# A change to a kernel

A Trainium2 kernel in raw Bass. Each change is traced through the code before it is run; then its result is given, and at the end why.

## The inputs

The reference program's inputs, by name, type and shape:

~~~text
L0_attn_x: float32 [1, 4096, 256]
L0_attn_ln_gamma: float32 [256]
L0_attn_ln_beta: float32 [256]
L0_attn_W_up: float32 [256, 256]
L0_attn_b_up: float32 [256]
L0_attn_conv_w: float32 [128, 1, 3]
L0_attn_conv_b: float32 [128]
L0_attn_W_delta: float32 [128, 128]
L0_attn_b_delta: float32 [128]
L0_attn_W_B: float32 [128, 64]
L0_attn_W_C: float32 [128, 64]
L0_attn_A_log: float32 [128, 64]
L0_attn_D: float32 [128]
L0_attn_W_down: float32 [128, 256]
L0_attn_b_down: float32 [256]
L0_ffn_gate: float32 [256, 8]
L0_ffn_experts_w1: float32 [8, 256, 1024]
L0_ffn_experts_w2: float32 [8, 1024, 256]
L0_ffn_experts_w3: float32 [8, 256, 1024]
~~~

## The kernel

This version passes the check below. Parts that the changes do not touch are left out, as marked.

~~~python
from contextlib import ExitStack
import numpy as np
import concourse.bass as bass
from concourse import mybir
P = 128
T, D, E, I, N = 4096, 256, 8, 1024, 64
NT = T // P
CH = 512
NC = T // CH
TC = CH // P
PAIRS = P // 2
QUADS = PAIRS // 4
PAIR_COUNT = NC * PAIRS
SLOT = P
FULL = 2 * T // SLOT
TILES = FULL + E - 1
KS = I // P
STEPS = KS // 2
SW = 2 * SLOT
WROW = 2 * 2 * P + D
BLOCKS = 2 * NT
BATCH = 4
BATCHES = BLOCKS // BATCH
TR = 4
H_RING, P_RING, B_RING, D_RING = 8, 8, 2, 4
EARLY_SETS, SETS = 3, 7
YH_RING = 6
# ... lines 28 to 37 stand in the diff
                  right=("pairs", 20),
                  exp=("delta", 2), ln=("delta", 3),
                  less=("delta", 4), sum=("delta", 5), round=("delta", 10), low=("delta", 11), store=("delta", 13),
                  stack=("delta", 17))
WORK_PARTS = dict(sum=4, conv=3, add=2, tanh=2, sigmoid=2)
BIAS_AT = 61
TURNING = 22
AGAIN_AT = (NC - 1) * PAIRS + 10
def turns_by_pair():
# ... lines 47 to 53 stand in the diff
        for j in range(STEPS):
            by_pair[first + STEP_PAIR[form][j]].append(("step", i, j))
            by_pair[first + OUT_PAIR[form][j]].append(("out", i, j))
    def next_free(s):
        return next(p for p in range(s, PAIR_COUNT) if sum(LOAD_OF[kind] for kind, i, j in by_pair[p]) <= 2)
    for c in range(NC):
        if c > 0:
            at = PAIRS * c + 6
            for h in range(2):
                at = next_free(at)
                by_pair[at].append(("down", c - 1, h))
        if c + 1 < NC:
# ... lines 66 to 73 left out
PAIR_OF = {t: s for s, here in enumerate(BY_PAIR) for t in here}
RESULTS_AT = min(PAIR_OF[("out", TILES - 1, STEPS - 1)] + 8, PAIR_COUNT - 1)
TURNS = [t for here in BY_PAIR for t in here if t[0] != "out"]
NUMBER = {t: i for i, t in enumerate(TURNS)}
def work_by_pair():
    work = [[] for _ in range(PAIR_COUNT)]
    for c in range(1, NC):
        for name, (kind, after) in WORK_AFTER.items():
            for r in range(WORK_PARTS.get(name, 1)):
                first = PAIRS * (c - 1) if kind == "pairs" else PAIR_OF[(kind, c, 0)]
                work[first + after + r].append((name, c, r))
    return work
WORK = work_by_pair()
def mamba_and_experts(nc, x, gam, bet, w_up, b_up, conv_w, conv_b, w_dl, b_dl, w_b2, w_c2, a_log,
                      dvec, w_dn, b_dn, gate, w_all, c_ident, c_upper, c_pick, c_win, c_first,
                      c_start, c_token, out):
    with ExitStack() as ctx:
        def sb(name, shape, dt=F32):
            return ctx.enter_context(nc.sbuf_tensor(name, shape, dt))
        def sem(name):
            return ctx.enter_context(nc.semaphore(name))
# ... lines 95 to 98 left out
        xn = sb("xn", [P, NT, D])
# ... lines 100 to 133 left out
        quarter = sb("quarter", [P, 4])
        rs2 = sb("rs2", [P, NT])
        route = sb("route", [P, 8, NT])
        row_i = sb("row_i", [P, TILES], I32)
        new_i = sb("new_i", [P, TILES], I32)
        live_i = sb("live_i", [P, TILES], I32)
        wup = hid[:, 0:2, :]
        upper, cpick = hid[:, 2, 0:P], hid[:, 2, P:P + 32]
        ones, first, start, token = (hid[:, 3, a:b] for a, b in ((0, P), (P, P + E), (P + E, P + E + TILES),
                                                                 (P + E + TILES, P + E + TILES + NT)))
        gsb = hid[:, 3, 2 * P - 2 * E:2 * P].rearrange("p (h e) -> p h e", h=2)
        w_in = ue[:, :, 0:P]
# ... lines 146 to 151 stand in the diff
        h_ring, p_ring = ring[:, 0:H_RING, :], ring[:, H_RING:H_RING + P_RING, :]
        b_ring = ring[:, H_RING + P_RING:H_RING + P_RING + B_RING, :]
        dl_ring = ring[:, H_RING + P_RING + B_RING:H_RING + P_RING + B_RING + D_RING, :]
        stat = ring[:, 14, 0:6 * NT].rearrange("p (n k) -> p n k", k=6)
        mv = ring[:, 14, 192:192 + 2 * NT].rearrange("p (n k) -> p n k", k=2)
        rs, ve, root, ve2, root2 = (ring[:, 14, 256 + NT * k:256 + NT * (k + 1)] for k in range(5))
        def small(k, n=NT * E):
            return ring[:, 16 + k // 2, (k % 2) * 256:(k % 2) * 256 + n]
        def columns(b):
            return (xg, o_sb)[b % 2][:, :, :].rearrange("p s c -> p (s c)").rearrange("p (n c) -> p n c", c=P)
        def hots(b):
            home = ring[:, 8 + 2 * (b % 2):10 + 2 * (b % 2), :].rearrange("p a t -> p (a t)")
# ... lines 164 to 188 left out
        banks = [ctx.enter_context(nc.psum_tensor(f"bank{i}", [P, 512], F32)) for i in range(8)]
        a_bank, du_bank, y_bank = banks[0:2], banks[2:4], banks[4]
        gu_bank, o_bank = banks[5:7], banks[7]
        def last_bank(c, h):
            return banks[2 * (c % 2) + h]
        def bank_of(turn):
            return gu_bank[NUMBER[turn] % 2]
        def product_bank(c, kind):
            return bank_of((kind, c, 0)) if c else banks[7]
        def half_banks(c):
            return banks[2:4] if c % 2 == 0 else gu_bank
        s_x = [sem(f"s_x{i}") for i in range(4)]
        s_first, s_cst, s_ones, s_mask, s_pick, s_xst = (sem(k) for k in ("s_first", "s_cst", "s_ones", "s_mask", "s_pick", "s_xst"))
        s_setup, s_aneg, s_norm1, s_yh, s_stat, s_root = (sem(k) for k in ("s_setup", "s_aneg", "s_norm1", "s_yh", "s_stat", "s_root"))
        s_xtr, s_xev, s_ytr, s_yev = (sem(k) for k in ("s_xtr", "s_xev", "s_ytr", "s_yev"))
        s_lr, s_lrev, s_logit, s_lcopy, s_lback = (sem(k) for k in ("s_lr", "s_lrev", "s_logit", "s_lcopy", "s_lback"))
        s_rt, s_rex, s_rex2, s_cnt, s_slot, s_table = (sem(k) for k in ("s_rt", "s_rex", "s_rex2", "s_cnt", "s_slot", "s_table"))
        s_equal, s_val, s_hot, s_perm, s_placed = (sem(k) for k in ("s_equal", "s_val", "s_hot", "s_perm", "s_placed"))
        s_gatew, s_tapset = sem("s_gatew"), sem("s_tapset")
        s_cv, s_cvs, s_taps, s_first_sum, s_tanh, s_sig, s_u, s_sr = (sem(k) for k in ("s_cv", "s_cvs", "s_taps", "s_first_sum", "s_tanh", "s_sig", "s_u", "s_sr"))
        s_dp, s_bc, s_bcev, s_sp, s_dlt, s_hi = (sem(k) for k in ("s_dp", "s_bc", "s_bcev", "s_sp", "s_dlt", "s_hi"))
# ... lines 210 to 212 left out
        s_sel, s_exp, s_bm, s_scan = (sem(k) for k in ("s_sel", "s_exp", "s_bm", "s_scan"))
# ... lines 214 to 232 left out
        def _(sp):
            sp.dma_start(ident[:, :], c_ident).then_inc(s_first, 16)
            sp.dma_start(gsb[:, :, :], gate.rearrange("(h p) e -> p h e", p=P)).then_inc(s_first, 16)
            sp.dma_start(token[:, :], c_token).then_inc(s_first, 16)
            sp.dma_start(cpick, c_pick).then_inc(s_first, 16)
            for q in range(4):
                sp.dma_start(xn[:, 8 * q:8 * q + 8, :],
                             x[0, 1024 * q:1024 * q + 1024, :].rearrange("(n p) c -> p n c", p=P)).then_inc(s_x[q], 16)
            for dst, src in ((upper, c_upper), (win[:, :], c_win.rearrange("(c n) w -> n c w", c=2)),
                             (first[:, :], c_first), (start[:, :], c_start),
# ... lines 243 to 248 left out
                sp.dma_start(dst, src).then_inc(s_cst, 16)
            for q in range(4):
                sp.wait_ge(s_norm1, 2 * q + 2)
                sp.dma_start(xn_d[1024 * q:1024 * q + 1024, :].rearrange("(n p) c -> p n c", p=P),
                             xn[:, 8 * q:8 * q + 8, :]).then_inc(s_xst, 16)
            def store_parts(c):
                sp.wait_ge(s_dlt, (c + 1) * KD)
                sp.dma_start(delta_d[:, cols(c)], stage("dlt")).then_inc(s_partd, 16)
                for n, name in enumerate(("hi", "lo")):
                    sp.dma_start(parts_d[n, :, cols(c)], stage(name)).then_inc(s_partd, 16)
            def load_stack(c):
                sp.wait_ge(s_partd, STORES * (c + 1))
                ge(sp, s_sel, PAIRS * (c - 1))
                for n in range(2):
                    sp.dma_start(stack[64 * n:64 * n + 64, c % 2, :, :].bitcast(F32),
                                 parts_d[n, :, cols(c)].rearrange("(j c) t -> c j t", c=64)).then_inc(s_stack[c % 2], 16)
            rows_at, is_new = {}, {}
            def load_weights(i, steps):
                if i not in rows_at:
                    rows_at[i] = sp.value_load(row_i[0:1, i:i + 1], min_val=0, max_val=(E - 1) * KS)
                    is_new[i] = sp.value_load(new_i[0:1, i:i + 1], min_val=0, max_val=1)
                slots = [2 * j + r for j in steps for r in range(2)]
                with sp.If(is_new[i] > 0):
                    for k in slots:
                        ge(sp, s_o, STEPS * (i - 1) + k // 2 + 1)
                        sp.dma_start(wring[:, k, :], w_all[bass.ds(rows_at[i] + k, 1), :, :].rearrange("a p c -> p (a c)")
                                     ).then_inc(s_w[k], 16)
                with sp.Else():
                    for k in slots:
                        ge(sp, s_o, STEPS * (i - 1) + k // 2 + 1)
                        sp.sem_inc(s_w[k], 16)
            def load_results(c):
                for m in range(2):
                    sp.dma_start(result_rows(c, m),
                                 results[m * T + c * CH:m * T + (c + 1) * CH, :].rearrange("(n p) c -> p n c", p=P)
# ... lines 284 to 289 stand in the diff
                    if name == "store":
# ... lines 291 to 300 stand in the diff
                if s == RESULTS_AT:
                    sp.wait_ge(s_o, STEPS * TILES)
                    sp.wait_ge(s_res, 16 * TILES)
                    for c in range(EARLY_SETS):
                        load_results(c)
                if s == AGAIN_AT:
                    sp.wait_ge(s_bm, (NC - 1) * PAIRS)
                    sp.wait_ge(s_hc, (NC - 1) * PAIRS)
                    sp.wait_ge(s_partd, STORES * NC)
                    sp.wait_ge(s_red, QUADS * (NC - 1) + 1)
                if s >= AGAIN_AT and (s - AGAIN_AT) % 5 == 0 and s < AGAIN_AT + 5 * NC:
                    c = (s - AGAIN_AT) // 5
                    sp.dma_start(x_again[c], x[0, cols(c), :].rearrange("(n p) c -> p n c", p=P)).then_inc(s_again, 16)
            sp.wait_ge(s_gated, NC)
            sp.wait_ge(s_carry, NC * QUADS)
            for c in range(EARLY_SETS, SETS):
                load_results(c)
            for c in range(NC):
                sp.wait_ge(s_fin, 2 * c + 2)
                sp.dma_start(out[0, cols(c), :].rearrange("(n p) c -> p n c", p=P), out_rows(c)).then_inc(s_st[c % 4], 16)
                if c + SETS < NC:
                    load_results(c + SETS)
            for k in range(4):
                sp.wait_ge(s_st[k], 16 * NC // 4)
# ... lines 325 to 335 stand in the diff
                pool.indirect_dma_start(xg[:, i % 2, :], None, xn_d,
                                        bass.IndirectOffsetOnAxis(source[:, i:i + 1], 0)).then_inc(s_xg, 16)
            def state_by_c(s):
                c = s // PAIRS
                if s % PAIRS == 0:
                    pool.wait_ge(s_bcev, 2 * c + 2)
                if s == 0:
                    pool.wait_ge(s_perm, BATCHES)
                pool.wait_ge(s_scan, s + 1)
                ge(pool, s_red, (s - P_RING) // 4 + 1)
                pool.tensor_tensor(p_ring[:, s % P_RING, :], h_ring[:, s % H_RING, :], of_chunk(c_rep, c, 2),
                                   ALU.mult).then_inc(s_hc, 1)
            def bias_rows(c):
                pool.wait_ge(s_xst, 16 * 4)
                rows = xn[:, c * TC:(c + 1) * TC, 0:D]
                pool.tensor_tensor(rows, rows, bdn[:, :].unsqueeze(1).broadcast_to([P, TC, D]), ALU.add).then_inc(s_bias, 1)
            def hidden(i, j):
                k = STEPS * i + j
# ... lines 354 to 361 left out
            def after_outs(here):
                for turn, i, k in here:
                    if turn == "out" and k == STEPS - 1:
                        scatter_results(i)
            def after_turns(here):
                for turn, i, k in here:
                    if turn == "rows" and i + 1 < TILES:
                        gather_rows(i + 1)
# ... lines 370 to 392 left out
                    pool.wait_ge(s_sp, KS_P * c + 6)
                    pool.tensor_tensor(stage("wm"), stage("wm"), stage("ex"), ALU.subtract).then_inc(s_dlt, 1)
                elif part == 2:
                    pool.wait_ge(s_dlt, base + 2)
                    pool.tensor_tensor(stage("dlt"), stage("dlt"), stage("wm"), ALU.subtract).then_inc(s_dlt, 1)
                else:
                    pool.wait_ge(s_dlt, base + 3)
                    pool.wait_ge(s_u, c + 1)
                    pool.tensor_tensor(stage("du"), stage("dlt"), stage("u"), ALU.mult).then_inc(s_dlt, 1)
            def low_part(c):
                pool.wait_ge(s_hi, c + 1)
# ... lines 404 to 425 stand in the diff
                    elif name == "silu":
                        silu_of_left(c)
                    elif name == "right":
                        gate_of_right(c)
                    elif name == "sum":
                        delta_sum(c, r)
                    elif name == "low":
                        low_part(c)
                if s % PAIRS == BIAS_AT:
                    bias_rows(s // PAIRS)
            state_by_c(PAIR_COUNT - 1)
# ... lines 437 to 442 left out
        def _(act):
            def pick_columns(part):
                chosen = cpick.rearrange("p (a c) -> p a c", c=2).unsqueeze(2).broadcast_to([P, QUADS, N, 2])
                return act.activation(pick[:, part * QUADS:(part + 1) * QUADS, :].rearrange("p a (n c) -> p a n c", c=2),
                                      chosen, ACT.Identity, scale=mask[:, part:part + 1])
# ... lines 448 to 450 left out
            def evict_x(c):
                act.wait_ge(s_xtr, c + 1)
                ge(act, s_logit, c - 1)
                for h in range(2):
                    ins = act.activation(colsT[c % 2][:, h, :], banks[2 * (c % 2) + h][:, :], ACT.Copy)
                ins.then_inc(s_xev, 1)
# ... lines 457 to 460 left out
            def make_taps():
                act.wait_ge(s_setup, 1)
                for tap in range(3):
                    act.activation(taps[:, tap, :], ident[:, :], ACT.Identity, scale=half[:, tap:tap + 1])
                act.activation(taps[:, 3, :], ident[:, :], ACT.Identity, scale=vec[:, 11:12]).then_inc(s_tapset, 1)
# ... lines 466 to 470 left out
            for c in range(NC):
                if c in roots:
                    first_root(roots[c])
                if c == 7:
                    act.wait_ge(s_stat, 35)
                    act.activation(root2, ve2, ACT.Sqrt).then_inc(s_root, 1)
                evict_x(c)
                if c:
                    evict_logits(c - 1)
                if c == 5:
                    make_taps()
# ... lines 482 to 488 stand in the diff
                if c < 2:
                    act.wait_ge(s_logit, NC - 1 + c)
                ge(act, s_lr, c - 1)
                for h in range(2):
                    ins = act.activation(colsT[c % 2][:, h, :], banks[h][:, :], ACT.Identity,
                                         bias=vec[:, 2 + h:3 + h], scale=vec[:, h:h + 1])
                ins.then_inc(s_yev, 1)
            def evict_halves(c):
                left, right = half_banks(c)
                act.wait_ge(s_lr, c + 1)
                act.activation(c_rep[:, c, 2:CH + 2], left[:, :], ACT.Identity, bias=vec[:, 4:5])
                if c < NC - 1:
                    act.activation(c_rep[:, c + 1, 0:2], left[:, CH - 2:CH], ACT.Identity, bias=vec[:, 4:5])
                act.activation(b_rep[:, cols(c)], right[:, :], ACT.Identity, bias=half[:, 4:5], scale=0.5).then_inc(s_lrev, 1)
            def evict_conv(c):
                act.wait_ge(s_cv, c + 1)
                act.activation(stage("cv"), product_bank(c, "conv")[:, :], ACT.Identity, bias=half[:, 3:4]).then_inc(s_cvs, 1)
            def tap_product(c, part):
                if part == 0:
                    act.wait_ge(s_partd, STORES * c)
                    act.wait_ge(s_lrev, c + 1)
                tap = 2 - part
                act.activation(stage(("cv", "thl", "thr")[part]), of_chunk(c_rep, c, tap), ACT.Identity,
                               bias=0.0 if part else half[:, 3:4], scale=half[:, tap:tap + 1]).then_inc(s_taps, 1)
# ... lines 513 to 518 left out
            def sigmoids(c, part):
                act.wait_ge(s_tanh, 2 * c + 1 + part)
                name = ("thl", "thr")[part]
                act.activation(stage(name), stage(name), ACT.Identity, bias=1.0).then_inc(s_sig, 1)
            def softplus(c, part):
# ... lines 524 to 527 left out
                elif part == 1:
                    act.wait_ge(s_sp, KS_P * c + 1)
                    act.activation(stage("ex"), stage("ex"), ACT.Exp, scale=-1.0).then_inc(s_sp, 1)
                elif part == 2:
                    act.wait_ge(s_sp, KS_P * c + 3)
                    act.activation(stage("wm"), stage("ex"), ACT.Identity, bias=1.0).then_inc(s_sp, 1)
                    act.activation(stage("ln"), stage("ex"), ACT.Ln, bias=1.0).then_inc(s_sp, 1)
                else:
                    act.wait_ge(s_sp, KS_P * c + 4)
                    act.activation(stage("wm"), stage("wm"), ACT.Identity, bias=-1.0).then_inc(s_sp, 1)
# ... lines 538 to 558 left out
            def tanh_and_up(i, j):
                k, bank = STEPS * i + j, bank_of(("step", i, j))
                act.wait_ge(s_gu, k + 1)
                ge(act, s_gt, k)
                act.activation(th[:, :], bank[:, 0:SW], ACT.Tanh, scale=0.5).then_inc(s_th, 1)
                ge(act, s_hid, k - 1)
                act.activation(ue[:, k % 2, :], bank[:, SW:2 * SW], ACT.Copy).then_inc(s_ue, 1)
            def evict_out(i):
                act.wait_ge(s_o, STEPS * (i + 1))
                if i == 0:
                    act.wait_ge(s_placed, 5)
                ge(act, s_res, 16 * i)
                act.activation(o_sb[:, i % 2, :], o_bank[:, 0:D], ACT.Identity, scale=weight[:, i:i + 1]).then_inc(s_oev, 1)
# ... lines 572 to 587 left out
            def outs(here):
                for turn, i, k in here:
                    if turn == "out" and k == STEPS - 1:
# ... lines 591 to 593 left out
            scale_rows(0)
            evict_logits(NC - 1)
            scale_rows(1)
            evict_columns(0)
            scale_rows(2)
            act.activation(a_neg[:, :], a_neg[:, :], ACT.Exp).then_inc(s_aneg, 1)
            evict_halves(0)
            evict_columns(1)
            evict_conv(0)
            for part in range(2):
                tanhs(0, part)
            for part in range(2):
                sigmoids(0, part)
            act.wait_ge(s_rex, 1)
            act.activation(small(4, NT), small(3, NT), ACT.Exp).then_inc(s_rex2, 1)
            evict_halves(1)
            evict_columns(2)
            scale_rows(3)
            softplus(0, 0)
            softplus(0, 1)
# ... lines 614 to 631 stand in the diff
                load_delta(s)
            for s in range(PAIR_COUNT):
                if s + D_RING - 1 < PAIR_COUNT:
                    load_delta(s + D_RING - 1)
                act.wait_ge(s_dl[s % D_RING], 16 * (s // D_RING + 1))
                ge(act, s_scan, s - 1)
                act.activation(a_bank[s % 2][:, :], dl_ring[:, s % D_RING, :], ACT.Exp,
                               scale=a_neg[:, s % PAIRS:s % PAIRS + 1]).then_inc(s_exp, 1)
                for name, c, r in WORK[s]:
                    if name == "conv":
                        tap_product(c, r)
                    elif name == "tanh":
# ... lines 644 to 646 left out
                    elif name in ("exp", "ln", "less"):
                        softplus(c, 1 + ("exp", "ln", "less").index(name))
# ... lines 649 to 658 left out
            for c in range(NC):
                act.wait_ge(s_f, c + 1)
                ge(act, s_fin, 2 * (c - 1))
                for h in range(2):
                    act.activation(last_bank(c, h)[:, :].rearrange("p (n c) -> p n c", c=D),
                                   half_rows(result_rows(c, 0), h), ACT.Tanh, scale=0.5).then_inc(s_tf, 1)
        @block.vector
        def _(v):
# ... lines 667 to 679 left out
            def stat_step(ins):
                n_st[0] += 1
                ins.then_inc(s_stat, 1)
# ... lines 683 to 689 left out
            for q in range(4):
                own = slice(8 * q, 8 * q + 8)
                v.wait_ge(s_x[q], 16)
                for n in range(8 * q, 8 * q + 8):
                    ins = v.bn_stats(stat[:, n, :], xn[:, n, :])
                stat_step(ins)
                for n in range(8 * q, 8 * q + 8):
                    ins = v.bn_aggr(mv[:, n, :], stat[:, n, :])
                stat_step(ins)
# ... lines 699 to 701 left out
                for n in range(8 * q, 8 * q + 8):
                    ins = v.tensor_scalar(xn[:, n, :], xn[:, n, :], mv[:, n, 0:1], rs[:, n:n + 1], ALU.subtract, ALU.mult)
                    if n % TC == TC - 1:
                        ins.then_inc(s_norm1, 1)
# ... lines 706 to 716 left out
            refine(rs2[:, :], root2, ve2)
            n_rt = [0]
            def link(ins):
                n_rt[0] += 1
                ins.then_inc(s_rt, 1)
# ... lines 722 to 730 left out
            descend = first[:, :].unsqueeze(1).broadcast_to([P, NT, E])
            for m in range(2):
                ins = v.tensor_copy(ne(lg)[:, 16 * m:16 * m + 16, :], gu_bank[m][:, :].rearrange("p (n k) -> p n k", k=32)[:, :, 0:E])
            link(ins)
# ... lines 735 to 770 left out
            link(v.tensor_copy(whole, slot_hi))
            link(v.tensor_scalar(whole, whole, P - 1, None, ALU.bitwise_and))
            link(v.tensor_copy(slot_lo, whole))
            link(v.tensor_tensor(slot_hi, slot_hi, slot_lo, ALU.subtract))
            v.wait_ge(s_rex2, 1)
            link(v.tensor_scalar(den, ratio, 1.0, None, ALU.add))
            link(v.reciprocal(den, den))
            link(v.tensor_scalar(prob[:, 0, :], den, 0.5, None, ALU.mult))
            v.tensor_tensor(prob[:, 1, :], prob[:, 0, :], ratio, ALU.mult)
            for k in range(2):
                ins = v.tensor_scalar(goal[:, k, :], token[:, :], float(k * T + 1), None, ALU.add)
            ins.then_inc(s_slot, 1)
# ... lines 783 to 789 stand in the diff
                                            ALU.is_equal, ALU.mult)
                else:
                    v.tensor_tensor(hots(b)[:, :, 1, :], blocks(slot_hi, b).unsqueeze(2).broadcast_to([P, BATCH, TILES]),
                                    tiles[:, :].unsqueeze(1).broadcast_to([P, BATCH, TILES]), ALU.is_equal).then_inc(s_equal, 1)
                v.tensor_tensor(columns(b), blocks(slot_lo, b).unsqueeze(2).broadcast_to([P, BATCH, P]),
                                iota[:, :].unsqueeze(1).broadcast_to([P, BATCH, P]), ALU.is_equal).then_inc(s_hot, 1)
            def placed():
                goals, weights = y_bank[:, 0:TILES], y_bank[:, TILES:2 * TILES]
                v.wait_ge(s_perm, BATCHES)
                v.tensor_scalar(place[:, :], goals, 0.5, None, ALU.is_lt).then_inc(s_placed, 1)
                v.tensor_copy(weight[:, :], weights)
                v.wait_ge(s_placed, 1)
                v.scalar_tensor_tensor(out=place[:, :], in0=tiles[:, :], scalar=beyond[:, :], in1=place[:, :],
                                       op0=ALU.add, op1=ALU.mult).then_inc(s_placed, 1)
                v.wait_ge(s_placed, 2)
                v.scalar_tensor_tensor(out=place[:, :], in0=goals, scalar=-1.0, in1=place[:, :],
                                       op0=ALU.add, op1=ALU.add).then_inc(s_placed, 1)
                v.wait_ge(s_placed, 3)
                v.tensor_copy(dest[:, :], place[:, :]).then_inc(s_placed, 1)
                v.wait_ge(s_placed, 4)
# ... lines 810 to 816 stand in the diff
            link(v.tensor_tensor(tl, start[:, :].unsqueeze(2).broadcast_to([P, TILES, E]),
                                 ends.unsqueeze(1).broadcast_to([P, TILES, E]), ALU.is_ge))
            link(v.tensor_reduce(te2, tl, AX.X, ALU.add))
            link(v.tensor_scalar(new, te2, float(E), None, ALU.is_lt))
            link(v.tensor_copy(live_i[:, :], new))
            link(v.tensor_scalar(te2, te2, float(E - 1), float(KS), ALU.min, ALU.mult))
            v.memset(new[:, 0:1], 1.0)
# ... lines 824 to 831 stand in the diff
                    v.wait_ge(s_bcev, 2 * c + 1)
                v.wait_ge(s_sel, s + 1)
                ge(v, s_scan, s - B_RING + 1)
                v.tensor_tensor(b_ring[:, s % B_RING, :], du_bank[s % 2][:, :], b_rep[:, cols(c)], ALU.mult).then_inc(s_bm, 1)
            def scan(s):
                q = s % PAIRS
                v.wait_ge(s_exp, s + 1)
                v.wait_ge(s_bm, s + 1)
                ge(v, s_hc, s - H_RING + 1)
                ge(v, s_carry, (s - H_RING) // 4 + 1)
                v.tensor_tensor_scan(out=h_ring[:, s % H_RING, :], data0=a_bank[s % 2][:, :],
                                     data1=b_ring[:, s % B_RING, :], initial=carry[:, q:q + 1],
                                     op0=ALU.mult, op1=ALU.add).then_inc(s_scan, 1)
            def gates(here):
                for turn, i, j in here:
                    if turn == "step":
                        k = STEPS * i + j
# ... lines 849 to 854 left out
                v.wait_ge(s_red, QUADS * (c + 1))
                v.wait_ge(s_sr, c + 1)
                v.tensor_tensor(sr[:, c % 2, :], y_bank[:, :], sr[:, c % 2, :], ALU.mult).then_inc(s_gated, 1)
            def add_rows(c, h):
                v.wait_ge(s_dn, 2 * c + h + 1)
                v.wait_ge(s_bias, c + 1)
                rows = xn[:, c * TC + 2 * h:c * TC + 2 * h + 2, 0:D]
                v.tensor_tensor(rows, rows, bank_of(("down", c, h))[:, :].rearrange("p (n c) -> p n c", c=D), ALU.add
                                ).then_inc(s_add, 1)
            for s in range(PAIR_COUNT):
                mult(s)
# ... lines 866 to 873 stand in the diff
                if s:
                    for turn, t, h in BY_PAIR[s - 1]:
                        if turn == "down":
                            add_rows(t, h)
            scan(PAIR_COUNT - 1)
            gates(BY_PAIR[PAIR_COUNT - 1])
            gate_chunk(NC - 1)
            def mix(c):
                chain = [last_bank(c, h)[:, :].rearrange("p (n c) -> p n c", c=D) for h in range(2)]
                v.wait_ge(s_add, 2 * c + 2)
                ge(v, s_st[c % 4], 16 * (c // 4))
# ... lines 885 to 888 left out
                for h in range(2):
                    v.wait_ge(s_mix, 4 * c + h + 1)
                    v.scalar_tensor_tensor(out=chain[h], in0=chain[h], scalar=0.5,
                                           in1=half_rows(xn[:, c * TC:(c + 1) * TC, :], h),
# ... lines 893 to 903 left out
        def _(pe):
            pe.wait_ge(s_first, 16 * FIRSTS)
            def transpose_chunk(src, n0, pair):
                for h in range(2):
                    for n in range(TC):
                        ins = pe.transpose(pair[h][:, n * P:(n + 1) * P], src[:, n0 + n, h * P:(h + 1) * P], ident[:, :])
                return ins
            def logits(c):
# ... lines 912 to 914 left out
                for h in range(2):
                    for n in range(TC):
                        ins = pe.matmul(bank[32 * n:32 * n + 32, 0:P], wide_gate[:, h, :], colsT[c % 2][:, h, n * P:(n + 1) * P],
                                        start=(h == 0), stop=(h == 1), skip_group_check=True)
                ins.then_inc(s_logit, 1)
# ... lines 920 to 925 left out
            for c in range(NC):
                pe.wait_ge(s_norm1, c + 1)
                ge(pe, s_xev, c - 1)
                transpose_chunk(xn, c * TC, banks[2 * (c % 2):2 * (c % 2) + 2]).then_inc(s_xtr, 1)
                if c > 0:
                    logits(c - 1)
                if c > 1:
                    logits_back(c - 2)
            def transpose_y(c):
                pe.wait_ge(s_yh, c + 1)
                if c == 0:
# ... lines 937 to 944 stand in the diff
                elif c == 1:
                    pe.wait_ge(s_rt, 1)
                ge(pe, s_lrev, c - 1)
                for m, bank in enumerate(half_banks(c)):
# ... lines 949 to 954 stand in the diff
                    pe.wait_ge(s_tapset, 1)
                    pe.wait_ge(s_lcopy, NC)
                    pe.wait_ge(s_lrev, c + 1)
                    for tap in range(3):
                        ins = pe.matmul(product_bank(c, kind)[:, :], taps[:, tap, :], of_chunk(c_rep, c, tap),
                                        start=(tap == 0), stop=(tap == 2))
                    ins.then_inc(s_cv, 1)
                    return
                if kind == "delta":
                    pe.wait_ge(s_u, c + 1)
                elif c == 0 and kind == "b":
                    pe.wait_ge(s_sp, 2)
                elif c == 0:
                    pe.wait_ge(s_bcev, 1)
                w = wdl[:, :] if kind == "delta" else wbc[:, "bc".index(kind), :]
# ... lines 970 to 977 stand in the diff
                                    start=(b == 0 and n == 0), stop=(b == BATCHES - 1 and n == BATCH - 1))
                ins.then_inc(s_perm, 1)
            pe.wait_ge(s_cst, 16 * CONSTS)
            logits(NC - 1)
            logits_back(NC - 2)
            transpose_y(0)
            logits_back(NC - 1)
            left_right(0)
            pe.wait_ge(s_cnt, 1)
            pe.wait_ge(s_ones, 1)
            pe.matmul(y_bank[:, 0:256], upper, small(7), start=True, stop=True)
            pe.matmul(y_bank[:, 256:512], ones[:, :], small(7), start=True, stop=True).then_inc(s_cnt, 1)
            transpose_y(1)
            product(0, "conv")
            left_right(1)
            transpose_y(2)
            pe.wait_ge(s_setup, 1)
# ... lines 995 to 1012 stand in the diff
            def if_live(tile, products, bank, done):
                if tile < FULL:
                    products().then_inc(done, 1)
                    return
                if tile not in live:
                    live[tile] = pe.value_load(live_i[0:1, tile:tile + 1], min_val=0, max_val=1)
                with pe.If(live[tile] > 0):
                    products().then_inc(done, 1)
                with pe.Else():
                    pe.matmul(bank[:, 0:2], ident[:, :], ident[:, 0:2], start=True, stop=True).then_inc(done, 1)
            def reduce_quad(q):
                i = q % QUADS
                pe.wait_ge(s_hc, 4 * q + 4)
                if q == 0:
                    pe.wait_ge(s_placed, 3)
# ... lines 1028 to 1031 left out
                for g in range(4):
                    ins = pe.matmul(y_bank[32 * g:32 * g + 32, :], win[:, 30 - 2 * i:62 - 2 * i],
                                    p_ring[:, (4 * q + g) % P_RING, :], start=False, stop=(i == QUADS - 1),
                                    skip_group_check=True)
                ins.then_inc(s_red, 1)
            def down(c, h):
                pe.wait_ge(s_gated, c + 1)
                for n in range(2):
                    ins = pe.matmul(bank_of(("down", c, h))[:, n * D:(n + 1) * D], sr[:, c % 2, (2 * h + n) * P:(2 * h + n + 1) * P],
                                    wdn[:, :], start=True, stop=True)
                ins.then_inc(s_dn, 1)
            def expert_out(k):
                i, r = k // STEPS, k % STEPS
# ... lines 1045 to 1047 left out
                def products():
                    for m in range(2):
                        ins = pe.matmul(o_bank[:, 0:D], hid[:, k % 4, m * SLOT:(m + 1) * SLOT], wring[:, 2 * r + m, 4 * P:WROW],
                                        start=(r == 0 and m == 0), stop=(r == STEPS - 1 and m == 1), skip_group_check=True)
                    return ins
                if_live(i, products, o_bank, s_o)
            def transpose_rows(i):
                bank = bank_of(("rows", i, 0))
                pe.wait_ge(s_xg, 16 * (i + 1))
                def products():
                    for h in range(2):
                        ins = pe.transpose(bank[:, h * SLOT:(h + 1) * SLOT], xg[:, i % 2, h * P:(h + 1) * P], ident[:, :])
                    return ins
                if_live(i, products, bank, s_tr)
            def gate_and_up(i, j):
# ... lines 1063 to 1066 left out
                    pe.wait_ge(s_w[k], 16 * (i + 1))
                def products():
                    for r in range(2):
                        for m in range(2):
                            for h in range(2):
                                ins = pe.matmul(bank[:, m * SW + r * SLOT:m * SW + (r + 1) * SLOT],
                                                wring[:, 2 * j + r, (2 * m + h) * P:(2 * m + h + 1) * P],
                                                xgT[:, i % 2, h, :], start=(h == 0), stop=(h == 1))
                    return ins
                if_live(i, products, bank, s_gu)
            def spread(s):
                c, g, i16 = s // PAIRS, s % 4, (s % PAIRS) // 4
# ... lines 1079 to 1084 stand in the diff
            def bank_free(n):
                if n < 2:
                    pe.wait_ge(s_lrev, NC)
                    return
                kind, t, k = TURNS[n - 2]
                if kind == "step":
                    pe.wait_ge(s_gt, STEPS * t + k + 1)
                elif kind == "rows":
                    pe.wait_ge(s_xgT, t + 1)
                elif kind == "down":
                    pe.wait_ge(s_add, 2 * t + k + 1)
                elif kind == "delta":
                    pe.wait_ge(s_sp, KS_P * t + 2)
                else:
                    pe.wait_ge(s_bcev, 2 * t + 1 + "bc".index(kind))
            def turns(here):
                for turn in here:
                    kind, t, k = turn
                    if kind == "out":
                        expert_out(STEPS * t + k)
# ... lines 1105 to 1155 left out
~~~

## The check

Each version is built for the chip and then run in the instruction-level simulator with its race detector on. The run must end, and the outputs must be finite and agree with the reference within bounds. A version can fail by a data race, a semaphore race, a deadlock, NaN or inf, wrong values, a read of memory that it has not written, or a refusal by the build. The simulator fills memory that was never written with NaN and refuses most reads of bytes that still belong to an earlier tile.

## Change 1, to the kernel above

~~~diff
--- before.py
+++ after.py
@@ -28,10 +28,10 @@
 EPS = 1e-5
 F32, F32R, I32, U32 = mybir.dt.float32, mybir.dt.float32r, mybir.dt.int32, mybir.dt.uint32
 ALU, ACT, AX = mybir.AluOpType, mybir.ActivationFunctionType, mybir.AxisListType
-MOE_FIRST = 5
-PLACED_AT, GATHER_AT, WEIGHTS_AT = 1, 2, 1
+MOE_FIRST = 1
+SHARED = (1, 5, 7, 9, 11, 13, 15)
 LONG_TILES = 67
-LONG, SHORT = 7, 5
+LONG, SHORT, EXTRA = 7, 4, 18
 STEP_PAIR, OUT_PAIR, ROWS_PAIR = ((0, 2, 4, 5), (0, 1, 2, 3)), ((3, 6, 8, 8), (4, 4, 6, 6)), (6, 2)
 LOAD_OF = dict(step=4, out=2, rows=1, down=2, delta=2, b=2, c=2)
 WORK_AFTER = dict(conv=("pairs", 10), add=("pairs", 12), tanh=("pairs", 15), sigmoid=("pairs", 17), silu=("pairs", 19),
@@ -47,7 +47,8 @@
     by_pair = [[] for _ in range(PAIR_COUNT + 1)]
     by_pair[MOE_FIRST - 1].append(("rows", 0, 0))
     for i in range(TILES):
-        first = MOE_FIRST + LONG * min(i, LONG_TILES) + SHORT * max(i - LONG_TILES, 0)
+        full = min(i, LONG_TILES)
+        first = MOE_FIRST + LONG * full + EXTRA * full // LONG_TILES + SHORT * (i - full)
         form = int(i >= LONG_TILES)
         if i + 1 < TILES:
             by_pair[first + ROWS_PAIR[form]].append(("rows", i + 1, 0))
@@ -146,6 +147,8 @@
         wide_gate = gt[:, 0, 0:64].rearrange("p (h k) -> p h k", k=32)
         logits_T = th[:, :].rearrange("p (a t) -> p a t", a=2)
         yh = wring[:, :, :].rearrange("p k c -> p (k c)").rearrange("p (n c) -> p n c", c=D)
+        def yh_row(c):
+            return (YH_RING - 1 - c % YH_RING) * TC
         prob, slot_hi, slot_lo, goal = (route[:, 2 * k:2 * k + 2, :] for k in range(4))
         ring = arena[:, :].rearrange("p (r t) -> p r t", t=CH)
         colsT = (xgT[:, :, :, :].rearrange("p (x a) h t -> p x (a h t)", x=2), ring[:, 22:24, :])
@@ -284,6 +287,11 @@
                                  ).then_inc(s_ld[c], 16)
             store_parts(0)
             load_stack(0)
+            sp.wait_ge(s_table, 1)
+            sp.wait_ge(s_ytr, YH_RING)
+            load_weights(0, (0, 1))
+            sp.wait_ge(s_ytr, NC)
+            load_weights(0, (2, 3))
             for s in range(PAIR_COUNT):
                 c, at = s // PAIRS, s % PAIRS
                 for name, cc, r in WORK[s]:
@@ -291,10 +299,6 @@
                         store_parts(cc)
                     elif name == "stack":
                         load_stack(cc)
-                if s == WEIGHTS_AT:
-                    sp.wait_ge(s_ytr, NC)
-                    sp.wait_ge(s_table, 1)
-                    load_weights(0, range(STEPS))
                 for turn, i, j in BY_PAIR[s]:
                     if turn == "out" and i + 1 < TILES:
                         load_weights(i + 1, [j])
@@ -325,11 +329,11 @@
         @block.gpsimd
         def _(pool):
             def values_of_halves(b):
-                pool.wait_ge(s_equal, b // 2 + 1)
+                pool.wait_ge(s_equal, SHARED.index(b) + 1)
                 shape = [P, BATCH, TILES]
                 goals, weights = hots(b)[:, :, 0, :], hots(b)[:, :, 1, :]
                 pool.tensor_tensor(goals, weights, blocks(goal, b).unsqueeze(2).broadcast_to(shape), ALU.mult).then_inc(s_val, 1)
-                pool.wait_ge(s_val, 2 * (b // 2) + 1)
+                pool.wait_ge(s_val, 2 * SHARED.index(b) + 1)
                 pool.tensor_tensor(weights, weights, blocks(prob, b).unsqueeze(2).broadcast_to(shape), ALU.mult).then_inc(s_val, 1)
             def gather_rows(i):
                 ge(pool, s_tr, i)
@@ -404,22 +408,22 @@
                 pool.tensor_tensor(stage("lo").bitcast(F32R), stage("du"), stage("hi"), ALU.subtract).then_inc(s_dlt, 1)
             silu_of_left(0)
             gate_of_right(0)
+            pool.wait_ge(s_slot, 1)
+            values_of_halves(SHARED[0])
             for part in range(4):
                 delta_sum(0, part)
             low_part(0)
-            pool.wait_ge(s_slot, 1)
-            for b in range(1, BATCHES, 2):
+            for b in SHARED[1:]:
                 values_of_halves(b)
+            pool.wait_ge(s_placed, 5)
+            pool.wait_ge(s_xst, 16 * 4)
+            gather_rows(0)
             for s in range(PAIR_COUNT):
                 if s:
                     state_by_c(s - 1)
                     after_turns(BY_PAIR[s - 1])
                 if s > 1:
                     after_outs(BY_PAIR[s - 2])
-                if s == GATHER_AT:
-                    pool.wait_ge(s_placed, 5)
-                    pool.wait_ge(s_xst, 16 * 4)
-                    gather_rows(0)
                 for name, c, r in WORK[s]:
                     if name == "add":
                         add_taps(c, r)
@@ -482,7 +486,7 @@
             def scale_rows(c):
                 ge(act, s_ytr, c - YH_RING + 1)
                 for n in range(c * TC, (c + 1) * TC):
-                    ins = act.activation(yh[:, n % (YH_RING * TC), :], xn[:, n, :], ACT.Identity, scale=rs2[:, n:n + 1])
+                    ins = act.activation(yh[:, yh_row(c) + n % TC, :], xn[:, n, :], ACT.Identity, scale=rs2[:, n:n + 1])
                 ins.then_inc(s_yh, 1)
             def evict_columns(c):
                 act.wait_ge(s_ytr, c + 1)
@@ -614,18 +618,20 @@
             evict_b(0)
             softplus(0, 2)
             softplus(0, 3)
+            evict_columns(3)
             evict_halves(2)
-            evict_columns(3)
             evict_c(0)
             scale_rows(4)
             high_part(0)
+            evict_columns(4)
+            scale_rows(5)
             evict_halves(3)
-            evict_columns(4)
-            for c in range(5, NC):
-                scale_rows(c)
-                evict_halves(c - 1)
-                evict_columns(c)
-            evict_halves(NC - 1)
+            for c in range(4, NC):
+                if c + 1 < NC:
+                    evict_columns(c + 1)
+                if c + 2 < NC:
+                    scale_rows(c + 2)
+                evict_halves(c)
             act.wait_ge(s_setup, 2)
             act.wait_ge(s_slot, 1)
             for s in range(D_RING - 1):
@@ -783,7 +789,7 @@
             def one_hots(b):
                 v.wait_ge(s_slot, 1)
                 ge(v, s_perm, b - 1)
-                if b % 2 == 0:
+                if b not in SHARED:
                     for n in range(BATCH):
                         for m, rep in enumerate((goal, prob)):
                             v.tensor_scalar(hots(b)[:, n, m, :], tiles[:, :], blocks(slot_hi, b)[:, n:n + 1], blocks(rep, b)[:, n:n + 1],
@@ -810,7 +816,7 @@
                 v.tensor_scalar(source[:, :], dest[:, :], T - 1, None, ALU.bitwise_and).then_inc(s_placed, 1)
             v.wait_ge(s_aneg, 1)
             v.tensor_scalar(a_neg[:, :], a_neg[:, :], -1.0, None, ALU.mult).then_inc(s_setup, 1)
-            for b in range(BATCHES // 2):
+            for b in range(2):
                 one_hots(b)
             tl = ring[:, 12:14, :].rearrange("p a t -> p (a t)")[:, 0:TILES * E].rearrange("p (t e) -> p t e", e=E)
             te2, new = ring[:, 15, 0:TILES], ring[:, 15, P:P + TILES]
@@ -824,8 +830,9 @@
             link(v.tensor_tensor(new[:, 1:TILES], te2[:, 1:TILES], te2[:, 0:TILES - 1], ALU.not_equal))
             v.tensor_copy(row_i[:, :], te2)
             v.tensor_copy(new_i[:, :], new).then_inc(s_table, 1)
-            for b in range(BATCHES // 2, BATCHES):
+            for b in range(2, BATCHES):
                 one_hots(b)
+            placed()
             def mult(s):
                 c = s // PAIRS
                 if s % PAIRS == 0:
@@ -866,8 +873,6 @@
                 if s:
                     scan(s - 1)
                     gates(BY_PAIR[s - 1])
-                if s == PLACED_AT:
-                    placed()
                 c, at = s // PAIRS, s % PAIRS
                 if c and at == 5:
                     gate_chunk(c - 1)
@@ -937,8 +942,8 @@
                     pe.wait_ge(s_xev, NC - 1)
                 else:
                     pe.wait_ge(s_yev, c)
-                transpose_chunk(yh, (c % YH_RING) * TC, banks[0:2]).then_inc(s_ytr, 1)
-            def left_right(c):
+                transpose_chunk(yh, yh_row(c), banks[0:2]).then_inc(s_ytr, 1)
+            def left_right(c, between=()):
                 pe.wait_ge(s_yev, c + 1)
                 if c == 0:
                     pe.wait_ge(s_xev, NC)
@@ -949,6 +954,9 @@
                     for h in range(2):
                         ins = pe.matmul(bank[:, :], wup[:, h, m * P:(m + 1) * P], colsT[c % 2][:, h, :],
                                         start=(h == 0), stop=(h == 1))
+                    if m == 0:
+                        for b in between:
+                            place_batch(b)
                 ins.then_inc(s_lr, 1)
             def product(c, kind):
                 if kind == "conv":
@@ -970,8 +978,8 @@
                 pe.matmul(product_bank(c, kind)[:, :], w, stage("u"), start=True, stop=True).then_inc(s_dp if kind == "delta" else s_bc, 1)
             def place_batch(b):
                 pe.wait_ge(s_hot, b + 1)
-                if b % 2:
-                    pe.wait_ge(s_val, b + 1)
+                if b in SHARED:
+                    pe.wait_ge(s_val, 2 * SHARED.index(b) + 2)
                 for n in range(BATCH):
                     ins = pe.matmul(y_bank[:, 0:2 * TILES], columns(b)[:, n, :],
                                     hots(b)[:, n, :, :].rearrange("p a h -> p (a h)"),
@@ -995,18 +1003,20 @@
             product(0, "delta")
             left_right(2)
             product(0, "b")
+            place_batch(0)
             transpose_y(3)
             product(0, "c")
-            left_right(3)
-            placed_to = 0
-            for c in range(4, NC):
-                transpose_y(c)
-                left_right(c)
-                for b in range(placed_to, min(placed_to + 3, BATCHES)):
+            place_batch(1)
+            place_batch(2)
+            placed_to = 3
+            for c in range(3, NC):
+                if c + 1 < NC:
+                    transpose_y(c + 1)
+                left_right(c, range(placed_to, min(placed_to + 2, BATCHES)))
+                upto = min(placed_to + (5 if c == 5 else 4), BATCHES)
+                for b in range(placed_to + 2, upto):
                     place_batch(b)
-                placed_to += 3
-            for b in range(placed_to, BATCHES):
-                place_batch(b)
+                placed_to = upto
             pe.wait_ge(s_pick, 1)
             pe.wait_ge(s_table, 1)
             live = {}
@@ -1079,6 +1089,8 @@
                 if s % PAIRS == 0:
                     pe.wait_ge(s_stack[c % 2], 32 * (c // 2 + 1))
                     pe.wait_ge(s_bcev, 2)
+                if s == 0:
+                    pe.wait_ge(s_lrev, NC - 1)
                 ge(pe, s_bm, s - 1)
                 pe.matmul(du_bank[s % 2][:, :], pick[:, QUADS * (g % 2) + i16, :], stack[:, c % 2, g // 2, :],
                           start=True, stop=True).then_inc(s_sel, 1)
~~~

### Trace

1. The diff in order:
 - Schedule constants: `MOE_FIRST` 5→1, `SHORT` 5→4, `EXTRA` 18. These move turns among pairs and touch `gu_bank`, `o_bank`, `hid`, `wring`.
 - `SHARED` replaces "odd b". Indices into `s_equal` and `s_val`.
 - `yh_row(c)` reverses the `yh` slots inside `wring`.
 - SP loads tile 0 weights before the loop, in two halves.
 - Pool: `values_of_halves(SHARED[0])` before `delta_sum`; `gather_rows(0)` before the loop.
 - ACT: order of `evict_columns`, `scale_rows`, `evict_halves`.
 - DVE: two `one_hots` before the table, 14 after; `placed()` before the loop.
 - PE: `left_right` with batches between its banks; `transpose_y(c+1)` before `left_right(c)`; new wait on `s_lrev` in `spread(0)`.

2. Schedule. TILES = 71. Tile 66 starts at 1+462+17 = 480, tile 67 at 1+469+18 = 488, tile 70 at 500. Its last out is at 506, below 512. `RESULTS_AT` = min(514, 511) = 511. The last scatter is issued by Pool at s = 508, so SP's wait for `16 * TILES` at 511 needs nothing later.

3. Does SHORT = 4 break the `hid` or `wring` ring? For a short tile, out 0 and out 1 are at +4 and the next tile's step 0 is also at +4. Tile i is appended before tile i+1, so PE meets `out(i,0)` first. SP, at that out, waits `s_o` and loads slots 0, 1; step 0 waits `s_w[k]`. Outs 2, 3 at +6 precede next steps 2 (+6, appended later) and 3 (+7). No wait points backwards. At 66→67, outs 2, 3 fall at 488 while steps 2, 3 of tile 67 are at 490, 491. The last out of a short tile is +6, the next tile's first is +8, so `o_bank` groups do not interleave.

4. Rows turns: short tiles put rows(i+1) at +2, writing `xgT[(i+1)%2]`, last used by tile i-1 whose steps ended at first-1 (for i = 67, at 485, before rows(68) at 490). The step-to-out gap stays at least 3 pairs, as in the long form (5→8). The positions of delta, b and c come from lines 66 to 73, which are left out. In long tiles only offset 3 (load 2) and the spare pairs pass `next_free`, about one in seven, as with the old constants; a "stack" at delta+17 should still fall inside the 64 pairs, but the starting offsets cannot be confirmed.

5. `yh_row`: 24 rows of 256 = 6144 = 8·768 columns, exactly `wring`. c=0→20, 1→16, 2→12, 3→8, 4→4, 5→0, 6→20, 7→16. Slots 0–3 are columns 0–3071, rows 0–11, chunks 3, 4, 5. `sp.wait_ge(s_ytr, YH_RING)` covers all three. Slots 4–7 hold rows 12–23, chunks 2, 0/6, 1/7; `s_ytr` ≥ 8 covers them. `scale_rows(6)` waits `s_ytr` ≥ 1 and `scale_rows(7)` ≥ 2, matching the slots they replace. PE reads through the same `yh_row(c)`.

6. Are the register loads early? `row_i` is copied just before `new_i`, whose copy increments `s_table`; SP waits it. The Trainium skill says VectorE is strict FIFO and that engine increments fire on completion. The second `load_weights(0, ...)` reuses the cached registers. Each `s_w[k]` still gets 16 for tile 0.

7. `SHARED` counts. BATCHES = 16. DVE increments `s_equal` for b = 1, 5, 7, ..., 15; Pool waits 1..7. `s_val` is 2 per shared batch; PE waits 2·index+2: b=1→2, b=5→4, b=15→14. Batch 3 takes the first branch and writes both halves of `hots` itself. Its slot is batch 1's, and `ge(v, s_perm, b - 1)` = 2 says PE has finished batch 1, which itself followed Pool's values.

8. Startup deadlock? Pool now waits `s_slot` and `s_equal` ≥ 1 before `delta_sum`. `s_slot` needs `s_rex2`, which ACT gives after the sigmoids, before softplus. `one_hots(1)` has no `s_perm` wait. ACT's softplus needs product delta, hence `s_u`, from silu, which Pool issues earlier. No cycle. `place_batch(0)` needs `s_hot` 1 only; batch 1 needs Pool's first values; batch 2 needs `s_hot` 3, after the table and `s_perm` ≥ 1.

9. ACT against PE:
 - ACT: columns 3 (`s_ytr` 4, `s_lr` 2), halves 2 (`s_lr` 3), `evict_c(0)`, scale 4, high part, columns 4, scale 5, halves 3. PE has already issued transpose 3 and product c before batch 1.
 - PE c=3: `transpose_y(4)` needs `s_yev` 4, `s_yh` 5; columns 4 then needs `s_lr` 3. `left_right(3)` needs `s_yev` 4, `s_lrev` 2, and batches 3, 4 need `s_perm` 2, 3 on DVE. Then batches 5, 6: Pool's values(5) follow `low_part(0)`, which needs ACT's high part, before columns 4. All supplied.
 - c=4: transpose 5, `left_right(4)` with 7, 8, then 9, 10. Columns 5 needs `s_lr` 4.
 - c=5: transpose 6 needs `s_yh` 7, scale 6, which follows columns 5. Batches 11, 12, then 13, 14, 15 (5 taken).
 - c=6: transpose 7; range(16, 16) and range(18, 16) are empty. c=7: ACT does columns 7 in trip 6, then halves 6, 7. All 16 batches occur once, in order.

10. Overwrites from the swapped order: `transpose_y(c+1)` writes banks 0, 1 after `s_yev` ≥ c+1. `evict_columns(c+1)` writes `colsT[(c+1)%2]` after `s_lr` ≥ c, so `left_right(c-1)` has finished. `left_right(c)` waits `s_lrev` ≥ c-1, freeing the bank pair of c-2. Batches between m=0 and m=1 write `y_bank`, bank 4, whereas the halves use 2, 3 or 5, 6; the m=0 group is already closed. The Trainium skill says a starting matmul clears bits only in its own bank and quadrants, so the long `y_bank` group survives.

11. `small` and `tl` scratch: could `load_delta` write rows 18–21 before `small` has been read? ACT reaches it after halves 7, after `left_right(7)`, after batch 2, which waited `s_hot` 3, issued by DVE after the table. Closed. `p_ring` row 8 overlaps `hots`; Pool waits `s_perm` 16.

12. Early gather and placement. `placed()` waits `s_perm` 16, all supplied before PE's loop. Pool waits `s_placed` 5, so `columns` in `xg` is dead before the gather writes it, and `source` is written. `rows(0)` at pair 0 waits `s_xg` 16; gather 1 follows `s_tr` ≥ 1. `hid` slots alias `wup`, `cpick` and `start`: turns 0 and 1 wait `s_lrev` NC, and PE waited `s_pick` and `s_table` before step 0, so Pool's `hidden` is ordered behind those readers.

13. Does `spread(0)` collide with the reader of halves 6 in banks 2, 3? The added `pe.wait_ge(s_lrev, NC - 1)` needs 7, reached when halves 6 is read. Halves 7 uses banks 5, 6, guarded by `bank_free`. `a_bank` is banks 0, 1, whose last reader is ACT's columns 7; `left_right(7)` waits for its `s_yev` 8, and ACT's halves 7 wait for `s_lr` 8 ahead of its exp.

14. Weighing: no faulty line was found. The riskiest new access is SP's DMA into `wring` slots 0–3 while later `yh` chunks live, closed by `sp.wait_ge(s_ytr, YH_RING)` with the reversed rows. Remaining doubt lies in the hidden turn placement and the tails of the PE and ACT loops. The forecast is that the version ends and agrees with the reference.

Verdict before the run: it passes the check (chance of passing: 84 in 100).

### Result

The version passed the check. It also gave the right result on a Trainium2 chip.

## Why change 1 passed

A near version failed with a data race:

~~~text
PsumBankConflict: PSUM bank conflict (core 0): Activation READ(bank2) and the earlier PE WRITE(bank2) both use PSUM bank 2, partitions 0-31, and nothing orders them: the earlier instruction is PE instruction #327 and engine Activation is only synchronized with PE instructions through #322.
Prior Instruction I-22894 :  PE Matmult wait:S[s_bcev]>=2 out=[dt.float32@bank2_set:[[512, 128], [1, 512]]] in=[dt.float32r@stack_set:[[2048, 128], [1, 512]], dt.float32r@pick_set:[[4096, 128], [1, 128]]] start_tensor_calc=True stop_tensor_calc=True tile_size=(128, 128) tile_position=(0, 0)  update:S[s_sel]++1
[cut]
~~~

From that version to this one:

~~~diff
--- before.py
+++ after.py
@@ -1090,4 +1090,6 @@
                     pe.wait_ge(s_stack[c % 2], 32 * (c // 2 + 1))
                     pe.wait_ge(s_bcev, 2)
+                if s == 0:
+                    pe.wait_ge(s_lrev, NC - 1)
                 ge(pe, s_bm, s - 1)
                 pe.matmul(du_bank[s % 2][:, :], pick[:, QUADS * (g % 2) + i16, :], stack[:, c % 2, g // 2, :],
~~~

The weakest place is PSUM bank 2 at the start of the pair loop. `half_banks(6)` is `banks[2:4]`, and `du_bank` is the same pair. ACT reads those banks in `evict_halves(6)`, and `spread(0)` writes bank 2.

In the passing kernel ACT ran `evict_halves(c - 1)` before `evict_columns(c)`. The wait `pe.wait_ge(s_yev, c + 1)` in `left_right(7)`, for 8, therefore also covered the read of halves 6. In the changed code trip 6 runs `evict_columns(7)` first and `evict_halves(6)` after it, so `s_yev` 8 says nothing about that read. `left_right(7)` otherwise waits only for `s_lrev` 6, which covers halves 0 to 5.

The added `pe.wait_ge(s_lrev, NC - 1)` asks for 7, so halves 6 has been read before bank 2 is written. The write of bank 3 by `spread(1)` follows on PE behind the same wait.

Without that line the checker reported PE I-22894, a matmul with `pick` and `stack` into bank 2, against an unordered Activation READ. The message does not print the reader; it is likely `evict_halves(6)`.

The deciding rule is in the message and in the Trainium skill's PSUM page: two engines must be kept apart by bank and quadrant, here partitions 0-31. The version with the wait passed in the simulator and gave the right result on a chip; the near version on a chip is not run.

The trace in hindsight. The forecast was right. Step 13 decided it: it ties the added wait for 7 to the read of halves 6. Neither it nor step 10 says that the swapped ACT order took away the cover that `s_yev` used to give.

Step 4 is false in "only offset 3 (load 2) and the spare pairs pass `next_free`". After a spare pair the previous outs fall on offset 0, so offset 1 has load 0 and passes as well; pair 2, offset 1 of tile 0, is also empty.

Step 4 also rested on left-out lines for the places of delta, b and c; the pass settles that doubt for the simulator run, and the chip result came out right too. Step 14 ranked the `wring` load as riskiest; the near run shows bank 2 was a real danger.

To carry over. When two evictions on one engine are swapped, check each wait on the one now earlier: if it also covered the other's PSUM read, the next writer of that bank must be ordered after that read in another way, for example by a wait on that read's own semaphore.
